# A change to a kernel

A Trainium2 kernel in raw Bass. Each change is traced through the code before it is run; then its result is given, and at the end why.

## The inputs

From the reference program:

~~~python
kernel_name = 'mk_decoder_postln_d4_seqx_r4_43de13'
~~~

The reference program's inputs, by name, type and shape:

~~~text
x: float32 [2, 1024, 256]
ctx_1024: float32 [2, 154, 256]
mask_1xSxS2_ff0: float32 [1, 1024, 154]
L0_attn_Wq: float32 [256, 256]
L0_attn_Wk: float32 [256, 256]
L0_attn_Wv: float32 [256, 256]
L0_attn_Wb: float32 [256, 4]
L0_attn_conv_q: float32 [256, 1, 4]
L0_attn_conv_k: float32 [256, 1, 4]
L0_attn_conv_v: float32 [256, 1, 4]
L0_attn_g: float32 [64]
L0_attn_Wo: float32 [256, 256]
L0_xattn_Wq: float32 [256, 256]
L0_xattn_bq: float32 [256]
L0_xattn_Wk: float32 [256, 16]
L0_xattn_bk: float32 [16]
L0_xattn_Wv: float32 [256, 16]
L0_xattn_bv: float32 [16]
L0_xattn_Wo: float32 [256, 256]
L0_xattn_bo: float32 [256]
L0_ffn_index_b: int32 [512]
L0_ffn_index_t: int32 [512]
L0_ffn_sw1: float32 [128, 256]
L0_ffn_sb1: float32 [128]
L0_ffn_sw2: float32 [128, 256]
L0_ffn_sb2: float32 [128]
L0_ffn_sw3: float32 [256, 128]
L0_ffn_sb3: float32 [256]
L0_ffn_s_ln_g: float32 [128]
L0_ffn_s_ln_b: float32 [128]
L0_ffn_sg_w: float32 [1, 256]
L0_ffn_sg_b: float32 [1]
L0_ffn_eg_w: float32 [8, 256]
L0_ffn_eg_b: float32 [8]
L0_ffn_exp_bias: float32 [8]
L0_ffn_ew1: float32 [8, 128, 256]
L0_ffn_eb1: float32 [8, 128]
L0_ffn_ew2: float32 [8, 128, 256]
L0_ffn_eb2: float32 [8, 128]
L0_ffn_ew3: float32 [8, 256, 128]
L0_ffn_eb3: float32 [8, 256]
L0_ffn_sel_ln_g: float32 [128]
L0_ffn_sel_ln_b: float32 [128]
L1_attn_W_dq: float32 [256, 64]
L1_attn_W_uq: float32 [64, 256]
L1_attn_q_ln_g: float32 [64]
L1_attn_q_ln_b: float32 [64]
L1_attn_W_dkv: float32 [256, 64]
L1_attn_W_ukv: float32 [64, 512]
L1_attn_kv_ln_g: float32 [64]
L1_attn_kv_ln_b: float32 [64]
L1_attn_W_o: float32 [256, 256]
L1_xattn_kernel_q: float32 [1, 1, 256, 256]
L1_xattn_kernel_k: float32 [1, 1, 256, 256]
L1_xattn_kernel_v: float32 [1, 1, 256, 256]
L1_xattn_bias_q: float32 [256]
L1_xattn_bias_k: float32 [256]
L1_xattn_bias_v: float32 [256]
L1_ffn_w_gate: float32 [1024, 256]
L1_ffn_w_up: float32 [1024, 256]
L1_ffn_w_down: float32 [256, 1024]
L2_attn_W_qkv: float32 [768, 256]
L2_attn_W_out: float32 [256, 256]
L2_xattn_Wq: float32 [256, 256]
L2_xattn_bq: float32 [256]
L2_xattn_Wk: float32 [256, 256]
L2_xattn_bk: float32 [256]
L2_xattn_Wv: float32 [256, 256]
L2_xattn_bv: float32 [256]
L2_xattn_Wo: float32 [256, 256]
L2_xattn_bo: float32 [256]
L2_ffn_wqkv: float32 [2, 256, 1536]
L2_ffn_q_scale: float32 [2, 64]
L2_ffn_k_scale: float32 [2, 64]
L2_ffn_wo: float32 [2, 512, 256]
L2_ffn_ln_g: float32 [2, 256]
L2_ffn_ln_b: float32 [2, 256]
L2_ffn_w1: float32 [2, 256, 1364]
L2_ffn_b1: float32 [2, 1364]
L2_ffn_w2: float32 [2, 682, 256]
L2_ffn_b2: float32 [2, 256]
L3_attn_W_in: float32 [256, 1024]
L3_attn_conv_w: float32 [512, 1, 4]
L3_attn_conv_b: float32 [512]
L3_attn_W_out: float32 [512, 256]
L3_xattn_Wq: float32 [256, 256]
L3_xattn_bq: float32 [256]
L3_xattn_Wkv: float32 [256, 512]
L3_xattn_bkv: float32 [512]
L3_xattn_Wo: float32 [256, 256]
L3_xattn_bo: float32 [256]
L3_ffn_Wg: float32 [8, 256]
L3_ffn_W1: float32 [8, 256, 1024]
L3_ffn_b1: float32 [8, 1024]
L3_ffn_W2: float32 [8, 1024, 256]
L3_ffn_b2: float32 [8, 256]
~~~

## The kernel

This version passes the check below. Parts that the changes do not touch are left out, as marked.

~~~python
from contextlib import ExitStack, contextmanager
import numpy as np
import concourse.bass as bass
from concourse import mybir
F32 = mybir.dt.float32
BF16 = mybir.dt.bfloat16
I32 = mybir.dt.int32
U32 = mybir.dt.uint32
ALU = mybir.AluOpType
ACT = mybir.ActivationFunctionType
AX = mybir.AxisListType.X
P = 128
B = 2
S = 1024
D = 256
DC = D // P
TOK = B * S
NT = TOK // P
BLK = 512
# ... lines 20 to 51 left out
def setup(nc, K, w):
    with phase(nc, K.sems, "loaded ones_set masks_set") as (block, s):
        @block.sync
        def _(sp):
            sp.dma_start(K.XT[0][:], w["xT"]).then_inc(s["loaded"], 16)
# ... lines 57 to 60 left out
        def _(pool):
# ... lines 62 to 68 left out
            select(K.ident[:], ALU.is_equal, 0, [[-1, P]], 1, src=ones).then_inc(s["masks_set"], 1)
# ... lines 70 to 84 left out
def finish(nc, K, wt, src, n_k, bias=None, relu=False):
    xo = K.XT[1 - K.cur]
    names = "biased y_done sum_done stats_done std_done recip_done tok_done back_turned copied"
    with ExitStack() as es, phase(nc, K.sems, names) as (block, s):
# ... lines 89 to 146 left out
        def _(pool):
            for t in range(NT) if bias is not None else ():
                pool.tensor_tensor(K.Xtok[:, t, :], K.Xtok[:, t, :], bias, ALU.add).then_inc(s["biased"], 1)
        @block.scalar
        def _(act):
            def normalise(p):
                act.wait_ge(s["recip_done"], p + 1)
                for t in pair(p):
                    tok = K.Xtok[:, t, :]
                    act.activation(tok, tok, ACT.Identity, bias=st[:, t, 2:3], scale=st[:, t, 8:9]).then_inc(s["tok_done"], 1)
# ... lines 157 to 161 left out
            for p in range(NT // 2 + 2):
                if p < NT // 2:
                    act.wait_ge(s["stats_done"], p + 1)
                    act.activation(st[:, 2 * p:2 * p + 2, 8:9], st[:, 2 * p:2 * p + 2, 1:2], ACT.Sqrt, bias=K.eps[:, 0:1]).then_inc(s["std_done"], 1)
# ... lines 166 to 169 left out
    K.cur = 1 - K.cur
def finish_features(nc, K, wt, src, n_k, bias, res):
    xo = K.XT[1 - K.cur]
    with ExitStack() as es, phase(nc, K.sems, "y_done sum_done turned stats_done std_done tok_done back_turned copied") as (block, s):
# ... lines 174 to 213 left out
        def _(dve):
            def add(j, h):
                dve.wait_ge(s["y_done"], DC * j + h + 1)
                y, old, out = K.bank[h][:], res[:, h, j * BLK:(j + 1) * BLK], rT[:, j % 2, h, :]
                dve.scalar_tensor_tensor(out=out, in0=y, scalar=bias[:, h:h + 1], in1=old, op0=ALU.add, op1=ALU.add).then_inc(s["sum_done"], 1)
# ... lines 219 to 245 left out
        def _(act):
            for p in range(NT // 2 + 1):
                if p < NT // 2:
                    act.wait_ge(s["stats_done"], p + 1)
                    act.activation(st[:, 2 * p:2 * p + 2, 8:9], st[:, 2 * p:2 * p + 2, 1:2], ACT.Sqrt, bias=K.eps[:, 0:1]).then_inc(s["std_done"], 1)
# ... lines 251 to 254 left out
    K.cur = 1 - K.cur
def project(nc, K, es, n_m, n_k, wt, src, evac_act, evac_dve, n_blk=NB, loads=(), width=lambda j: BLK):
# ... lines 257 to 305 left out
def copy_to(dst, bias=None, relu=False):
# ... lines 307 to 309 left out
        return act.activation(dst(m, j), src, ACT.Relu if relu else ACT.Identity, bias=bias(m))
# ... lines 311 to 321 left out
def ctx_values(nc, K, V, Wv, bias_row, relu, live=True):
# ... lines 323 to 405 left out
def cross_attention(nc, K, w, pre, scale, alibi=None):
    with ExitStack() as es:
# ... lines 408 to 410 left out
        with ExitStack() as inside:
# ... lines 412 to 416 left out
            with ExitStack() as temp:
# ... lines 418 to 431 left out
                with phase(nc, K.sems, "spread turned out") as (block, s):
# ... lines 433 to 446 left out
                    def _(pe):
                        for n in range(DC * B):
                            pe.wait_ge(s["spread"], n + 1)
                            for i, r in enumerate(PAIR_ROWS):
                                if PKT * n + i >= 8:
                                    pe.wait_ge(s["out"], PKT * n + i - 7)
                                for g in range(PAIRS_C):
                                    last = pe.transpose(K.bank[(PKT * n + i) % 8][0:r, g * P:(g + 1) * P],
                                                        VbT[:, n, g * PK + i * P:g * PK + i * P + r], K.ident[:])
# ... lines 456 to 473 left out
            with phase(nc, K.sems, names) as (block, s):
# ... lines 475 to 481 left out
                def _(pool):
                    def bias(m):
                        if m >= 2:
                            pool.wait_ge(s["min_done"], 3 * B * (m - 1))
                        tt, c, _ = order[B * m]
                        pool.tensor_tensor(bias_of[:, m % 2], middle(alibi[0][:, tt, :], HPC), inner(alibi[1][:, c * HPC:(c + 1) * HPC], CTX), ALU.mult).then_inc(s["biased"], 1)
                    if alibi:
                        bias(0)
                    for n in range(steps):
                        if alibi and n % B == 0 and n // B + 1 < steps // B:
                            bias(n // B + 1)
# ... lines 493 to 497 left out
                def _(pe):
# ... lines 499 to 507 left out
                    def turn(n, g):
                        pe.wait_ge(s["exp_done"], 3 * n + g + 1)
                        for j in range(4 * g, 4 * g + 4):
                            pair, i = divmod(j, PKT)
                            r = PAIR_ROWS[i]
                            last = pe.transpose(sc(n, g)[0:r, (j % 4) * P:(j % 4 + 1) * P], probs(n)[:, pair * PK + i * P:pair * PK + i * P + r], K.ident[:])
                        last.then_inc(s["turned"], 1)
                    def values(n):
# ... lines 516 to 527 left out
                        pe.transpose(K.bank[6 + n % 2][:, P:2 * P], Rx[:, n % 2, :], K.ident[:]).then_inc(s["recip_turned"], 1)
# ... lines 529 to 583 left out
                def _(act):
# ... lines 585 to 594 left out
                    for n in range(steps):
# ... lines 596 to 598 left out
                        for g, (h0, nh) in enumerate(GROUPS):
                            act.wait_ge(s["min_done"], 3 * n + g + 1)
                            for h in range(h0, h0 + nh):
                                p = probs(n)[:, h * CTX:(h + 1) * CTX]
                                src = p if alibi else sc(n, g)[:, (h - h0) * CTX:(h - h0 + 1) * CTX]
                                last = act.activation(p, src, ACT.Exp, bias=st(n, 0)[:, h:h + 1], scale=-1.0, accum_out=st(n, 1)[:, h:h + 1])
# ... lines 605 to 613 left out
        finish(nc, K, lambda k, t: Wo[:, k, :], tile_of_block(OT), DC, bias=bo[:])
# ... lines 615 to 631 left out
        load(nc, K, later=((rel[:], w["L3x_rel"]), (slopes[:], spread(w["L3x_slopes"]))))
# ... lines 633 to 637 left out
def L2_xattn(nc, K, w):
    with ExitStack() as es:
# ... lines 640 to 649 left out
        project(nc, K, es, DC, DC, lambda k, m: Wq[:, k, m * P:(m + 1) * P], block_of(K.XT[K.cur]), a, v)
# ... lines 651 to 659 left out
        with phase(nc, K.sems, "zeroed scored max_done exp_done normed turned probs_out pv_done out") as (block, s):
# ... lines 661 to 664 left out
            def _(pe):
# ... lines 666 to 682 left out
                for t in range(NT):
# ... lines 684 to 688 left out
                    pe.transpose(K.bank[2 + t % 2][:, 0:P], Pr[:, t % 2, 0:P], K.ident[:])
                    pe.transpose(K.bank[2 + t % 2][0:CTX - P, P:2 * P], Pr[:, t % 2, P:CTX], K.ident[:]).then_inc(s["turned"], 1)
# ... lines 691 to 718 left out
            def _(act):
                def exp(t):
# ... lines 721 to 723 left out
                    act.activation(Pr[:, t % 2, :], K.bank[t % 2][:, 0:CTX], ACT.Exp, bias=stat[:, t % 2, 0:1], scale=scale,
# ... lines 725 to 737 left out
        finish(nc, K, lambda k, t: Wo[:, k, :], tile_of_block(OT), DC, bias=bo[:])
def finish_tokens(nc, K, r):
    xo = K.XT[1 - K.cur]
    with ExitStack() as es, phase(nc, K.sems, "stats_done std_done tok_done turned") as (block, s):
# ... lines 742 to 756 left out
        def _(act):
            act.wait_ge(s["stats_done"], 1)
            act.activation(st[:, :, 8:9], st[:, :, 1:2], ACT.Sqrt, bias=K.eps[:, 0:1]).then_inc(s["std_done"], 1)
# ... lines 760 to 763 left out
        def _(pe):
            for t in range(NT):
# ... lines 766 to 768 left out
                for h in range(DC):
                    ins = pe.transpose(K.bank[t % 4][:, h * P:(h + 1) * P], K.Xtok[:, t, h * P:(h + 1) * P], K.ident[:])
                ins.then_inc(s["turned"], 1)
    K.cur = 1 - K.cur
TAPS = 4
# ... lines 774 to 778 left out
def L3_attn(nc, K, w):
    with ExitStack() as es:
        Wout = sbuf(es, nc, "Wout", [P, L3A_M, D])
        Y = sbuf(es, nc, "Y", [P, L3A_M, TOK])
        with ExitStack() as inside:
# ... lines 784 to 786 left out
            H = sbuf(inside, nc, "H", [P, L3A_M, B, TAPS - 1 + S])
# ... lines 788 to 791 left out
            with phase(nc, K.sems, "padded done gated h_done conv_done silu_gated silu_done") as (block, s):
                N = len(steps)
                @block.tensor
                def _(pe):
                    for n, (m, j) in enumerate(steps):
                        if n >= 4:
                            pe.wait_ge(s["h_done"], n - 3)
                        for part in range(2):
                            for k in range(DC):
                                col = (part * L3A_M + m) * P
                                last = pe.matmul(K.bank[2 * (n % 4) + part][:], Win[:, k, col:col + P], K.XT[K.cur][:, k, j * BLK:(j + 1) * BLK],
# ... lines 803 to 805 left out
                def _(act):
                    for n in range(N + 2):
                        if n < N:
                            act.wait_ge(s["done"], n + 1)
                            if n >= 2:
                                act.wait_ge(s["h_done"], n - 1)
# ... lines 812 to 818 left out
                def _(pool):
                    pool.memset(H[:, :, :, 0:TAPS - 1], 0.0).then_inc(s["padded"], 1)
# ... lines 821 to 824 left out
                def _(dve):
                    def gate(n):
# ... lines 827 to 829 left out
                        dve.tensor_tensor(H[:, m, b, TAPS - 1 + o:TAPS - 1 + o + BLK], K.bank[2 * (n % 4)][:], sg[:, n % 2, :],
                                          ALU.mult).then_inc(s["h_done"], 1)
                    dve.wait_ge(s["padded"], 1)
                    gate(0)
                    for n, (m, j) in enumerate(steps):
# ... lines 835 to 837 left out
                        dve.wait_ge(s["h_done"], n + 1)
                        if n >= 2:
                            dve.wait_ge(s["silu_done"], n - 1)
                        dve.tensor_scalar(acc[:, n % 2, :], H[:, m, b, o:o + BLK], cw[:, m, 0:1], cb[:, m:m + 1], ALU.mult, ALU.add)
                        for tap in range(1, TAPS):
                            dve.drain()
                            ins = dve.scalar_tensor_tensor(out=acc[:, n % 2, :], in0=H[:, m, b, o + tap:o + tap + BLK], scalar=cw[:, m, tap:tap + 1],
# ... lines 845 to 848 left out
EXPERTS = 8
INTER = 1024
IC = INTER // P
EW = DC * INTER
SLOT_TILES = (2 * TOK + EXPERTS * (P - 1)) // P
ROUND = 1.5 * 2.0 ** 23
def L3_ffn_layout(i):
    W1, W2 = np.asarray(i["L3_ffn_W1"]), np.asarray(i["L3_ffn_W2"])
    b1 = np.asarray(i["L3_ffn_b1"]).reshape(EXPERTS * IC, P).T
    return {"L3f_Wg": rows(np.asarray(i["L3_ffn_Wg"]).T), "L3f_W1": np.stack([rows(a) for a in W1]), "L3f_W2": np.stack([rows(a) for a in W2]),
# ... lines 859 to 869 left out
def L3_ffn(nc, K, w):
    xT = K.XT[K.cur]
# ... lines 872 to 874 left out
    with ExitStack() as es:
        slot = sbuf(es, nc, "slot_of_token", [P, 2, NT], U32)
        ew = sbuf(es, nc, "weights", [P, 4, NT])
        with ExitStack() as kept:
            W1 = sbuf(kept, nc, "W1", [P, EXPERTS * DC * INTER])
            W2 = sbuf(kept, nc, "W2", [P, EXPERTS * IC * D])
            b1 = sbuf(kept, nc, "b1", [P, EXPERTS * IC])
            token_at = sbuf(kept, nc, "token_at_slot", [P, SLOT_TILES], U32)
            w_at = sbuf(kept, nc, "weights_at", [P, 2, SLOT_TILES], I32)
            route_tokens(nc, K, w, xT, x_rows, W1, W2, b1, weights_in, slot, ew, token_at, w_at)
            run_experts(nc, K, x_rows, y_rows, W1, W2, b1, weights_in, token_at, w_at)
        GT = 4
        names = "gathered0 gathered1 gathered2 gathered3 stats_done std_done normed"
        with ExitStack() as inside, phase(nc, K.sems, names) as (block, s):
            gathered = [s["gathered0"], s["gathered1"], s["gathered2"], s["gathered3"]]
# ... lines 890 to 893 left out
            def _(pool):
                for k, tiles in enumerate(groups):
                    for t in tiles:
                        for i in range(2):
                            pool.indirect_dma_start(out=Y[:, t, i, :], out_offset=None, in_=y_rows[:, :],
                                                    in_offset=bass.IndirectOffsetOnAxis(ap=slot[:, i, t:t + 1], axis=0)).then_inc(gathered[k], 16)
# ... lines 900 to 924 left out
            def _(act):
                for k in range(len(groups)):
                    act.wait_ge(s["stats_done"], k + 1)
                    v = st[:, k * GT:(k + 1) * GT]
                    act.activation(v[:, :, 8:9], v[:, :, 1:2], ACT.Sqrt, bias=K.eps[:, 0:1]).then_inc(s["std_done"], 1)
# ... lines 930 to 936 left out
def route_tokens(nc, K, w, xT, x_rows, W1, W2, b1, weights_in, slot, ew, token_at, w_at):
    PAIRS = 2 * NT
    with ExitStack() as es:
        Wg = sbuf(es, nc, "Wg", [P, DC, EXPERTS])
        b2 = sbuf(es, nc, "b2", [EXPERTS, D])
# ... lines 942 to 945 left out
        L = sbuf(es, nc, "logits", [P, NT, EXPERTS])
        top = sbuf(es, nc, "top", [P, NT, 8])
        at = sbuf(es, nc, "top_index", [P, NT, 8], U32)
        atf = sbuf(es, nc, "top_index_f", [P, NT, 8])
        one = sbuf(es, nc, "one_hot", [P, 2, NT, EXPERTS])
        gates = sbuf(es, nc, "gates", [P, 2, NT, EXPERTS])
        chosen = sbuf(es, nc, "chosen", [P, NT, EXPERTS])
        upto = sbuf(es, nc, "chosen_up_to_tile", [P, 3, NT, EXPERTS])
        tiles = sbuf(es, nc, "tiles_of_expert", [P, 4, EXPERTS])
        sl = sbuf(es, nc, "slots", [P, 3, 2, NT])
        lo_hot = K.XT[1 - K.cur].rearrange("p c t -> p (c t)")[:, 0:PAIRS * P // 2].bitcast(BF16).rearrange("p (n j) -> p n j", j=P)
        hi_hot = sbuf(es, nc, "slot_tile_hot", [P, PAIRS, 2, SLOT_TILES], BF16)
        passed = sbuf(es, nc, "experts_passed", [P, SLOT_TILES, EXPERTS])
        found = sbuf(es, nc, "found", [P, 3, SLOT_TILES])
        gT = sbuf(es, nc, "gatesT", [EXPERTS, 2, P])
        names = "loaded x_stored counted scored ready exp_done gates_done mask_done ranked hot_done found turned turned_out bias_done bias_out"
        with phase(nc, K.sems, names) as (block, s):
            @block.sync
            def _(sp):
# ... lines 965 to 967 left out
                for e in range(EXPERTS):
                    sp.dma_start(W1[:, e * EW:(e + 1) * EW].rearrange("p (k n) -> p k n", k=DC), w["L3f_W1"][e]).then_inc(weights_in, 16)
                    sp.dma_start(W2[:, e * EW:(e + 1) * EW].rearrange("p (m n) -> p m n", m=IC), w["L3f_W2"][e]).then_inc(weights_in, 16)
# ... lines 971 to 977 left out
            def _(pe):
                pe.wait_ge(s["loaded"], 32)
                for t in range(NT):
                    for k in range(DC):
                        ins = pe.matmul(K.bank[0][:, t * EXPERTS:(t + 1) * EXPERTS], xT[:, k, t * P:(t + 1) * P], Wg[:, k, :], start=(k == 0), stop=(k == DC - 1))
# ... lines 983 to 985 left out
                pe.matmul(K.bank[5][:, 0:NT * EXPERTS], K.causal_T[:], m, start=True, stop=True)
                pe.matmul(K.bank[6][:, 0:NT * EXPERTS], K.ones[:, 0:P], m, start=True, stop=True).then_inc(s["ranked"], 1)
                pe.wait_ge(s["gates_done"], 1)
                for t in range(NT):
                    if t >= 2:
                        pe.wait_ge(s["turned_out"], t - 1)
                    pe.transpose(K.bank[1 + t % 2][0:EXPERTS, 0:P], gates[:, 0, t, :], K.ident[:]).then_inc(s["turned"], 1)
# ... lines 993 to 1002 left out
            def _(act):
                act.wait_ge(s["ready"], 1)
                act.activation(ew[:, 1, :], ew[:, 0, :], ACT.Exp).then_inc(s["exp_done"], 1)
                for t in range(NT):
# ... lines 1007 to 1009 left out
                    act.activation(gT[:, t % 2, :], K.bank[1 + t % 2][0:EXPERTS, 0:P], ACT.Copy).then_inc(s["turned_out"], 1)
            @block.vector
            def _(dve):
# ... lines 1013 to 1019 left out
                step(dve.tensor_copy, L[:], K.bank[0][:, 0:NT * EXPERTS].rearrange("p (t e) -> p t e", e=EXPERTS))
# ... lines 1021 to 1023 left out
                for t in range(NT):
                    dve.max_index(at[:, t, :], top[:, t, :], L[:, t, :])
                dve.tensor_tensor(ew[:, 0, :], top[:, :, 1], top[:, :, 0], ALU.subtract).then_inc(s["ready"], 1)
                dve.drain()
                step(dve.tensor_copy, atf[:], at[:])
                for i in range(2):
                    dve.tensor_tensor(one[:, i], middle(num[:, 0:EXPERTS], NT), inner(atf[:, :, i], EXPERTS), ALU.is_equal)
# ... lines 1031 to 1036 left out
                for i in range(2):
                    dve.tensor_tensor(gates[:, i], one[:, i], inner(ew[:, 2 + i, :], EXPERTS), ALU.mult)
# ... lines 1039 to 1042 left out
                dve.tensor_copy(total, K.bank[6][:, 0:NT * EXPERTS].rearrange("p (t e) -> p t e", e=EXPERTS))
                step(dve.tensor_copy, upto[:, 0], K.bank[6][:, 0:NT * EXPERTS].rearrange("p (t e) -> p t e", e=EXPERTS))
# ... lines 1045 to 1055 left out
                while d < EXPERTS:
                    dve.tensor_copy(tiles[:, 1 - c, 0:d], tiles[:, c, 0:d])
                    step(dve.tensor_tensor, tiles[:, 1 - c, d:], tiles[:, c, d:], tiles[:, c, 0:EXPERTS - d], ALU.add)
# ... lines 1059 to 1064 left out
                step(dve.tensor_tensor, end, end, K.bank[5][:, 0:NT * EXPERTS].rearrange("p (t e) -> p t e", e=EXPERTS), ALU.add)
# ... lines 1066 to 1078 left out
                dve.tensor_tensor(lo_hot, middle(num[:], PAIRS), inner(flat(lo), P), ALU.is_equal)
                step(dve.tensor_tensor, hi_hot[:, :, 0], middle(num[:, 0:SLOT_TILES], PAIRS), inner(flat(hi), SLOT_TILES), ALU.is_equal)
                for i in range(2):
                    v = hi_hot[:, i * NT:(i + 1) * NT]
                    dve.tensor_tensor(v[:, :, 1], v[:, :, 0], inner(place[:, 1], SLOT_TILES), ALU.mult)
                dve.drain()
                for i in range(2):
                    v = hi_hot[:, i * NT:(i + 1) * NT]
                    ins = dve.tensor_tensor(v[:, :, 0], v[:, :, 0], inner(place[:, 0], SLOT_TILES), ALU.mult)
                ins.then_inc(s["hot_done"], 1)
                step(dve.tensor_tensor, passed[:], middle(past, SLOT_TILES), inner(num[:, 0:SLOT_TILES], EXPERTS), ALU.is_le)
                step(dve.reduce_sum, found[:, 2], passed[:, :, 0:EXPERTS - 1], AX)
                for i, width in enumerate((EW, IC)):
                    step(dve.tensor_scalar, found[:, i], found[:, 2], float(width), None, ALU.mult)
                dve.tensor_copy(w_at[:], found[:, 0:2])
                dve.wait_ge(s["x_stored"], 16)
                for t in range(NT):
                    dve.wait_ge(s["bias_done"], t + 1)
                    dve.tensor_tensor(K.Xtok[:, t, :], K.bank[3 + t % 2][:, 0:D], K.Xtok[:, t, :], ALU.add).then_inc(s["bias_out"], 1)
                dve.wait_ge(s["found"], 1)
                step(dve.tensor_copy, found[:, 0:2], K.bank[7][:, 0:2 * SLOT_TILES].rearrange("p (a g) -> p a g", a=2))
                step(dve.scalar_tensor_tensor, found[:, 0], found[:, 0], float(P), found[:, 1], ALU.mult, ALU.add)
                dve.tensor_copy(token_at[:], found[:, 0])
def run_experts(nc, K, x_rows, y_rows, W1, W2, b1, weights_in, token_at, w_at):
    HALF = IC // 2
    TURNS = SLOT_TILES // 3
# ... lines 1105 to 1115 stand in the diff
            @block.gpsimd
            def _(pool):
                for g in range(SLOT_TILES):
                    if g >= 3:
                        pool.wait_ge(s["x_turned"], g - 2)
                    pool.indirect_dma_start(out=Xg[:, g % 3, :], out_offset=None, in_=x_rows[:, :],
                                            in_offset=bass.IndirectOffsetOnAxis(ap=token_at[:, g:g + 1], axis=0)).then_inc(gathered[g % 3], 16)
            @block.sync
            def _(sp):
                for q in range(3):
                    sp.sem_inc(stored[q], 16)
                with sp.Fori(0, TURNS) as i:
                    for q in range(3):
                        sp.wait_ge(s["y_out"], i * 3 + q + 4)
                        sp.dma_start(y_rows[bass.ds(i * (3 * P) + q * P, P), :], Yt[:, q, :]).then_inc(stored[q], 16)
                for q in range(3):
                    sp.wait_ge(stored[q], 16 * (TURNS + 1))
            @block.tensor
            def _(pe):
                def expert(i, q):
                    return pe.value_load(w_at[0:1, 0, bass.ds(i * 3 + q, 1)], min_val=0, max_val=(EXPERTS - 1) * EW)
                def turn_x(i, q):
                    pe.wait_ge(gathered[q], i * 16 + 16)
                    pe.wait_ge(s["x_out"], i * 3 + q + 1)
# ... lines 1140 to 1184 stand in the diff
                        tile(i, q, 2)
                for q in range(3):
                    tile(TURNS - 1, q, 2 - q)
# ... lines 1188 to 1218 stand in the diff
                        tile(i, q, 2)
                for q in range(3):
# ... lines 1221 to 1236 stand in the diff
def L1_ffn_layout(i):
    return {"L1f_Wg": rows(np.asarray(i["L1_ffn_w_gate"]).T), "L1f_Wu": rows(np.asarray(i["L1_ffn_w_up"]).T),
            "L1f_Wd": rows(np.asarray(i["L1_ffn_w_down"]).T)}
def L1_ffn(nc, K, w):
    xT = K.XT[K.cur]
    n_w = INNER * D
    with ExitStack() as es:
        r = sbuf(es, nc, "sum", [P, NT, D])
        Wq = [sbuf(es, nc, f"W{n}_int", [P, n_w // P], BF16) for n in "gud"]
        wsc = sbuf(es, nc, "w_scale", [P, 3, 3])
        xsc = sbuf(es, nc, "x_scale", [P, NT, 3])
        XqT = sbuf(es, nc, "XqT", [P, DC, TOK], BF16)
        with ExitStack() as inside:
            W = [sbuf(inside, nc, f"W{n}", [P, n_w // P]) for n in "gud"]
            junk = sbuf(inside, nc, "junk", [P, n_w // P])
            tmp = sbuf(inside, nc, "x_scaled", [P, NT, D])
            xq = sbuf(inside, nc, "xq", [P, 2, D], BF16)
            minus_round = sbuf(inside, nc, "minus_round", [P, 1])
            with phase(nc, K.sems, "loaded summed total stepped constant quantised turned out") as (block, s):
                @block.sync
                def _(sp):
                    for i, n in enumerate(("L1f_Wg", "L1f_Wu", "L1f_Wd")):
                        sp.dma_start(W[i][:], w[n].rearrange("p c n -> p (c n)")).then_inc(s["loaded"], 16)
                @block.scalar
                def _(act):
                    act.wait_ge(s["loaded"], 48)
# ... lines 1263 to 1270 left out
                    for i in range(3):
                        act.wait_ge(s["stepped"], i + 1)
                        act.activation(Wq[i][:], W[i][:], ACT.Identity, bias=minus_round[:, 0:1])
# ... lines 1274 to 1332 left out
        names = "scaled gate_done up_done silu_done h_done hq_done turned turned_out down_done sum_done"
        with phase(nc, K.sems, names) as (block, s):
            hsc = sbuf(es, nc, "h_scale", [P, 2, 4])
            G = sbuf(es, nc, "gate", [P, 2, INNER])
            H = sbuf(es, nc, "h", [P, INNER])
# ... lines 1338 to 1341 left out
            def _(pe):
                def inner_product(t, part):
                    if part == 0 and t >= 2:
                        pe.wait_ge(s["silu_done"], t - 1)
                    if part == 1 and t >= 1:
                        pe.wait_ge(s["h_done"], t)
# ... lines 1348 to 1354 left out
                for t in range(NT):
# ... lines 1356 to 1369 left out
                    ins.then_inc(s["down_done"], 1)
            @block.scalar
            def _(act):
                act.wait_ge(s["scaled"], 1)
                for t in range(NT + 1):
                    if t < NT:
                        act.wait_ge(s["gate_done"], t + 1)
                        if t >= 2:
                            act.wait_ge(s["h_done"], t - 1)
# ... lines 1379 to 1381 left out
                    if t > 0:
                        act.wait_ge(s["turned"], t)
                        if t >= 3:
                            act.wait_ge(s["down_done"], t - 2)
# ... lines 1386 to 1388 left out
            def _(dve):
# ... lines 1390 to 1392 left out
                dve.sem_inc(s["scaled"], 1)
                def total(t):
                    dve.wait_ge(s["down_done"], t + 1)
                    dve.scalar_tensor_tensor(out=r[:, t, :], in0=K.bank[5][:, 0:D], scalar=hsc[:, t % 2, 3:4], in1=K.Xtok[:, t, :],
                                             op0=ALU.mult, op1=ALU.add).then_inc(s["sum_done"], 1)
                for t in range(NT):
                    dve.wait_ge(s["silu_done"], t + 1)
                    dve.wait_ge(s["up_done"], t + 1)
                    for c in range(2):
                        ins = dve.scalar_tensor_tensor(out=H[:, c * BLK:(c + 1) * BLK], in0=K.bank[2 + c][:], scalar=wscale[:, t, 1:2],
                                                       in1=G[:, t % 2, c * BLK:(c + 1) * BLK], op0=ALU.mult, op1=ALU.mult)
                    ins.then_inc(s["h_done"], 1)
# ... lines 1405 to 1407 left out
                    quantise(dve, H[:], H[:], Hq[:, t % 2, :], hsc[:, t % 2, :]).then_inc(s["hq_done"], 1)
# ... lines 1409 to 1417 left out
def L2_attn(nc, K, w):
    xT = K.XT[K.cur]
    NQ = 2 * DC
    with ExitStack() as es:
        Wo = sbuf(es, nc, "Wo", [P, DC, D])
        OT = sbuf(es, nc, "OT", [P, DC, TOK])
        with ExitStack() as inside:
# ... lines 1425 to 1428 left out
            with ExitStack() as inn, phase(nc, K.sems, "done min_done exp_done out") as (block, s):
# ... lines 1430 to 1440 left out
                def _(dve):
                    dve.tensor_copy(same[:].rearrange("p (h d) -> p h d", d=HD), inner(K.head_rows[:], HD))
                    for n in range(len(steps) + 1):
# ... lines 1444 to 1448 left out
                        if n > 0:
# ... lines 1450 to 1457 left out
                            else:
                                dve.sem_inc(s["out"], 1)
# ... lines 1460 to 1497 left out
            with phase(nc, K.sems, "q_spread kv_done kv_out v_spread attn_done attn_out state_out o_done out") as (block, s):
# ... lines 1499 to 1501 left out
                def _(pe):
                    def prepare(n):
# ... lines 1504 to 1509 left out
                        pe.transpose(K.bank[2][:, P:2 * P], KT[:, c, ts], K.ident[:]).then_inc(s["kv_done"], 1)
# ... lines 1511 to 1547 left out
                def _(dve):
# ... lines 1549 to 1558 left out
                    for n in range(steps):
# ... lines 1560 to 1570 left out
                        if t % 8 == 0:
                            dve.sem_inc(s["state_out"], 1)
# ... lines 1573 to 1588 left out
def feature_ln(nc, K, J, n, halves_, src, dst, g, b):
    with ExitStack() as es, phase(nc, K.sems, "mean_done centred squared var_done std_done normed out") as (block, s):
# ... lines 1591 to 1631 left out
        def _(act):
# ... lines 1633 to 1640 left out
            for j in range(n):
# ... lines 1642 to 1646 left out
                act.activation(std[:, j % 2, :], K.bank[2 + j % 2][:], ACT.Sqrt, bias=K.eps[:, 0:1]).then_inc(s["std_done"], 1)
                act.wait_ge(s["normed"], j + 1)
                for h in range(halves_):
                    ins = act.activation(dst(j, h), xc[:, j % 2, h, :], ACT.Identity, scale=g(j)[:, h:h + 1], bias=b(j)[:, h:h + 1])
                ins.then_inc(s["out"], 1)
def feature_ln_rows(nc, K, J, n, halves_, src, dst, g, b):
    with ExitStack() as es, phase(nc, K.sems, "prepared mean_done centred squared var_done std_done recip_done spread normed out") as (block, s):
# ... lines 1654 to 1663 left out
        def _(pe):
# ... lines 1665 to 1682 left out
            for j in range(n):
                if j >= 4:
                    pe.wait_ge(s["normed"], j - 3)
                pe.matmul(K.bank[4 + j % 4][:], K.ident[:, j:j + 1].broadcast_to((P, P)), std[:], start=True, stop=True).then_inc(s["spread"], 1)
# ... lines 1687 to 1701 left out
        def _(act):
# ... lines 1703 to 1711 left out
            act.activation(std[0:n, :], K.bank[2][0:n, :], ACT.Sqrt, bias=K.eps[0:n, 0:1]).then_inc(s["std_done"], 1)
            for j in range(n):
                act.wait_ge(s["normed"], j + 1)
                for h in range(halves_):
                    act.activation(dst(j, h), dst(j, h), ACT.Identity, scale=g(j)[:, h:h + 1], bias=b(j)[:, h:h + 1])
# ... lines 1717 to 1721 left out
    turned = np.roll(np.arange(D).reshape(DC, P), P // 2, axis=1).ravel()
# ... lines 1723 to 1756 left out
def L1_attn(nc, K, w):
    xT = K.XT[K.cur]
    QT_ = S // P
    OT = K.XT[1 - K.cur]
    with ExitStack() as es:
        Wo = sbuf(es, nc, "Wo", [P, DC, D])
        with ExitStack() as inside:
# ... lines 1764 to 1812 left out
            with phase(nc, K.sems, names) as (block, s):
# ... lines 1814 to 1835 left out
                def _(pe):
# ... lines 1837 to 1855 left out
                    def turn(i):
# ... lines 1857 to 1859 left out
                        for kt in range(keys_of(i) // P):
                            ins = pe.transpose(turned[:, kt * P:(kt + 1) * P], Sc[:, i % ROT, kt * P:(kt + 1) * P], K.ident[:])
                        ins.then_inc(s["turned"], 1)
                    def values(quad, part):
# ... lines 1864 to 1879 left out
                        if part == QUAD - 1 and last:
                            pe.wait_ge(s["r_spread"], u + 1)
                            pe.transpose(ob(u)[:, P:2 * P], Rx[:, u % 2, :], K.ident[:]).then_inc(s["r_turned"], 1)
# ... lines 1883 to 1923 left out
                def _(act):
                    def exp(i):
# ... lines 1926 to 1930 left out
                        act.activation(p, p, ACT.Exp, bias=low[:, i % ROT:i % ROT + 1], scale=-1.0, accum_out=sums[:, u % 2, h:h + 1]).then_inc(s["exp_done"], 1)
# ... lines 1932 to 1953 left out
def L0_ffn_layout(i):
    g = lambda n: np.asarray(i["L0_ffn_" + n])
    up = lambda a, sh: np.concatenate([rows(g(a)[e].T) for e in range(L0E)] + [rows(g(sh).T)], axis=2)
# ... lines 1957 to 1986 left out
def L0_ffn(nc, K, w):
    xT = K.XT[K.cur]
    NJ = L0E + 1 + NB
    expert = lambda n: min(n, L0E)
    pool_of_rows = nc.dram_tensor("L0f_rows", [TOK + PICKED, D], F32, kind="Internal").ap()
    with ExitStack() as es:
# ... lines 1993 to 2002 left out
        with ExitStack() as inn:
            W1, W2 = (sbuf(inn, nc, n, [P, DC, (L0E + 1) * P]) for n in ("W1", "W2"))
# ... lines 2005 to 2014 left out
            with ExitStack() as ix, phase(nc, K.sems, "loaded rows_out counted index_done picked turned out") as (block, s):
# ... lines 2016 to 2019 left out
                at = sbuf(ix, nc, "flat_index", [P, PT4], U32)
# ... lines 2021 to 2034 left out
                def _(pool):
# ... lines 2036 to 2039 left out
                    for q in range(PT4):
                        pool.indirect_dma_start(out=Xm[:, q, :], out_offset=None, in_=pool_of_rows[0:TOK, :],
                                                in_offset=bass.IndirectOffsetOnAxis(ap=at[:, q:q + 1], axis=0)).then_inc(s["picked"], 16)
                @block.vector
                def _(dve):
# ... lines 2045 to 2051 left out
                    dve.scalar_tensor_tensor(out=at[:], in0=fc[:, 0], scalar=float(S), in1=fc[:, 1], op0=ALU.mult, op1=ALU.add).then_inc(s["index_done"], 1)
# ... lines 2053 to 2078 left out
            with ExitStack() as up, phase(nc, K.sems, "done silu_done z_done") as (block, s):
# ... lines 2080 to 2093 left out
                def _(act):
                    for n in range(NJ):
# ... lines 2096 to 2098 left out
                        act.activation(sl[:, n % 2, :], K.bank[2 * (n % 4)][:], ACT.Silu, bias=b1[:, expert(n):expert(n) + 1]).then_inc(s["silu_done"], 1)
# ... lines 2100 to 2107 left out
            with ExitStack() as gt, phase(nc, K.sems, "scored biased sigma_done ready weights_done") as (block, s):
# ... lines 2109 to 2111 left out
                at = sbuf(gt, nc, "top_index", [P, PT4, 8], U32)
# ... lines 2113 to 2155 left out
        with ExitStack() as gt, phase(nc, K.sems, "turned turned_out bias_done bias_out done added stats_done std_done stored") as (block, s):
# ... lines 2157 to 2173 left out
            def _(act):
# ... lines 2175 to 2177 left out
                act.activation(st[:, :, 8:9], st[:, :, 1:2], ACT.Sqrt, bias=K.eps[:, 0:1]).then_inc(s["std_done"], 1)
# ... lines 2179 to 2208 left out
        with phase(nc, K.sems, "stored gathered") as (block, s):
# ... lines 2210 to 2213 left out
            def _(pool):
                pool.wait_ge(s["stored"], 16)
                for t in range(NT):
                    pool.indirect_dma_start(out=K.Xtok[:, t, :], out_offset=None, in_=pool_of_rows[:, :],
                                            in_offset=bass.IndirectOffsetOnAxis(ap=home[:, t:t + 1], axis=0)).then_inc(s["gathered"], 16)
# ... lines 2219 to 2228 left out
def L0_attn(nc, K, w):
    xT = K.XT[K.cur]
    with ExitStack() as es:
# ... lines 2232 to 2234 left out
        with ExitStack() as q_life:
# ... lines 2236 to 2240 left out
            with ExitStack() as inn:
# ... lines 2242 to 2350 left out
                with ExitStack() as nn, phase(nc, K.sems, "squared summed root recip") as (block, s):
# ... lines 2352 to 2363 left out
                    def _(dve):
# ... lines 2365 to 2370 left out
                        dve.sem_inc(s["recip"], 1)
# ... lines 2372 to 2387 left out
            with ExitStack() as inn:
# ... lines 2389 to 2396 left out
                with phase(nc, K.sems, names) as (block, s):
                    a_done, m_ready, x_done = (s["a_done0"], s["a_done1"]), (s["m_ready0"], s["m_ready1"]), (s["x_done0"], s["x_done1"])
                    x_out, y_done = (s["x_out0"], s["x_out1"]), (s["y_done0"], s["y_done1"])
                    ROUNDS = NT // (2 * GT)
                    @block.tensor
                    def _(pe):
# ... lines 2403 to 2420 left out
                        for r in range(ROUNDS):
                            for u in range(2):
                                a_of(r, u)
                            for lv in range(1, LEVELS):
# ... lines 2425 to 2429 left out
                                for u in range(2):
                                    pe.wait_ge(x_out[u], r * (LEVELS - 1) + lv)
# ... lines 2432 to 2437 left out
                    def _(act):
                        for r in range(ROUNDS):
# ... lines 2440 to 2445 left out
                            for lv in range(1, LEVELS):
                                for u in range(2):
                                    act.wait_ge(x_done[u], r * (LEVELS - 1) + lv)
                                    act.activation(X[:, u], bank4(u, 0), ACT.Copy).then_inc(x_out[u], 1)
                    @block.vector
                    def _(dve):
                        for r in range(ROUNDS):
                            for u in range(2):
# ... lines 2454 to 2460 left out
                                dve.tensor_tensor(M[:, u], four(K.ident[:]), M[:, u], ALU.subtract).then_inc(m_ready[u], 1)
# ... lines 2462 to 2560 left out
            with ExitStack() as inn, phase(nc, K.sems, "d_done o_done squared summed root scaled o_normed turned out") as (block, s):
# ... lines 2562 to 2610 left out
                def _(act):
# ... lines 2612 to 2617 left out
                    act.activation(ms[:], ms[:], ACT.Sqrt, scale=1.0 / (D // L0H), bias=K.eps[:, 0:1]).then_inc(s["root"], 1)
# ... lines 2619 to 2625 left out
HIDP = 6 * P
# ... lines 2627 to 2909 left out
def L2_ffn(nc, K, w):
    x0, x1 = K.XT[K.cur], K.XT[1 - K.cur]
    with ExitStack() as es:
# ... lines 2913 to 2924 left out
        for l in range(L2D):
# ... lines 2926 to 2953 left out
            with ExitStack() as ff:
                W2 = sbuf(ff, nc, "W2", [P, HIDP // P, D])
                b2 = sbuf(ff, nc, "b2", [P, DC])
                GT = sbuf(ff, nc, "GT", [P, HIDP // P, TOK])
                with ExitStack() as inn:
                    W1 = sbuf(inn, nc, "W1", [P, DC, 2 * HIDP])
# ... lines 2960 to 2969 left out
                    with phase(nc, K.sems, "done gelu_done out") as (block, s):
# ... lines 2971 to 2981 left out
                        def _(act):
                            for n, (m, j) in enumerate(steps):
# ... lines 2984 to 2986 left out
                                act.activation(ge[:, n % 2, :], K.bank[2 * (n % 4) + 1][:], ACT.Gelu, bias=b1[:, HC + m:HC + m + 1]).then_inc(s["gelu_done"], 1)
                        @block.vector
                        def _(dve):
                            for n, (m, j) in enumerate(steps):
                                dve.wait_ge(s["gelu_done"], n + 1)
# ... lines 2992 to 3006 left out
        K = Fixed()
        K.sems, K.cur = [], 0
        K.out, K.stored = out, nc.alloc_semaphore("stored")
        K.late, K.late_count = nc.alloc_semaphore("late_weights"), 0
        K.XT = [sbuf(es, nc, f"XT{i}", [P, DC, TOK])[:] for i in range(2)]
        K.Xtok = sbuf(es, nc, "Xtok", [P, NT, D])
        K.ctxT = sbuf(es, nc, "ctxT", [P, DC, B, 256])
        K.ones = sbuf(es, nc, "ones", [P, 8 * P])
        K.ident = sbuf(es, nc, "ident", [P, P])
        K.identb = sbuf(es, nc, "identb", [P, P], BF16)
        K.causal_T = sbuf(es, nc, "causal_T", [P, P])
        K.head_cols = sbuf(es, nc, "head_cols", [P, 8, P])
        K.head_rows = sbuf(es, nc, "head_rows", [P, 8])
        K.above = sbuf(es, nc, "above", [P, P], BF16)
        K.below = sbuf(es, nc, "below", [P, P], BF16)
        K.live_keys = sbuf(es, nc, "live_keys", [P, 1])
        K.eps = sbuf(es, nc, "eps", [P, 1])
        K.psum = es.enter_context(nc.psum_tensor("psum", [P, 8, BLK], F32))
        K.bank = [K.psum[:, i, :] for i in range(8)]
# ... lines 3026 to 3058 left out
~~~

## The check

Each version is built for the chip and then run in the instruction-level simulator with its race detector on. The run must end, and the outputs must be finite and agree with the reference within bounds. A version can fail by a data race, a semaphore race, a deadlock, NaN or inf, wrong values, a read of memory that it has not written, or a refusal by the build. The simulator fills memory that was never written with NaN and refuses most reads of bytes that still belong to an earlier tile.

## Change 1, to the kernel above

~~~diff
--- before.py
+++ after.py
@@ -1105,11 +1105,10 @@
     with ExitStack() as es:
         Xg = sbuf(es, nc, "x_gathered", [P, 3, D])
         XgT = sbuf(es, nc, "x_gatheredT", [P, 3, DC, P])
-        H = K.XT[0][:, 0, 0:INTER]
-        HT = K.XT[1][:, 0, 0:INTER].rearrange("p (m t) -> p m t", m=IC)
+        HT = K.XT[1].rearrange("p c t -> p (c t)")[:, 0:3 * INTER].rearrange("p (q m t) -> p q m t", q=3, m=IC)
         Yt = sbuf(es, nc, "y", [P, 3, D])
         bt = sbuf(es, nc, "b1_of_tile", [P, 3, IC])
-        names = "gathered0 gathered1 gathered2 stored0 stored1 stored2 x_turned x_out b_set h_done h_out turned gelu_done down_done y_out"
+        names = "gathered0 gathered1 gathered2 stored0 stored1 stored2 x_turned x_out b_set h_done gelu_done down_done y_out"
         with phase(nc, K.sems, names) as (block, s):
             gathered = [s["gathered0"], s["gathered1"], s["gathered2"]]
             stored = [s["stored0"], s["stored1"], s["stored2"]]
@@ -1140,45 +1139,32 @@
                     for k in range(DC):
                         ins = pe.transpose(K.bank[7][:, k * P:(k + 1) * P], Xg[:, q, k * P:(k + 1) * P], K.ident[:])
                     ins.then_inc(s["x_turned"], 1)
-                def up(i, q, part, at):
+                def up(i, q, at):
                     pe.wait_ge(s["x_out"], i * 3 + q + 2)
-                    pe.wait_ge(s["h_out"], i * 6 + 2 * q + part + 1)
-                    for k in range(DC):
-                        ins = pe.matmul(K.bank[part][:], XgT[:, q, k, :], W1[:, bass.ds(at + (k * INTER + part * BLK), BLK)], start=(k == 0), stop=(k == DC - 1))
-                    ins.then_inc(s["h_done"], 1)
-                def turn_h(i, q, part):
-                    pe.wait_ge(s["h_out"], i * 6 + 2 * q + part + 3)
-                    pe.wait_ge(s["gelu_done"], i * 6 + 2 * q + part + 1)
-                    for m in range(HALF):
-                        c = part * HALF + m
-                        ins = pe.transpose(K.bank[2 + part][:, m * P:(m + 1) * P], H[:, c * P:(c + 1) * P], K.ident[:])
-                    ins.then_inc(s["turned"], 1)
+                    for part in range(2):
+                        pe.wait_ge(s["gelu_done"], i * 6 + 2 * q + part + 1)
+                        for m in range(HALF):
+                            for k in range(DC):
+                                ins = pe.matmul(K.bank[2 * q + part][:, m * P:(m + 1) * P], W1[:, bass.ds(at + (k * INTER + (part * HALF + m) * P), P)],
+                                                XgT[:, q, k, :], start=(k == 0), stop=(k == DC - 1))
+                        ins.then_inc(s["h_done"], 1)
                 def down(i, q, at):
-                    pe.wait_ge(s["y_out"], i * 3 + q + 1)
+                    pe.wait_ge(s["y_out"], i * 3 + q + 3)
                     for c in range(IC):
                         if c % HALF == 0:
-                            pe.wait_ge(s["gelu_done"], i * 6 + 2 * q + c // HALF + 3)
-                        ins = pe.matmul(K.bank[4 + q][:, 0:D], HT[:, c, :], W2[:, bass.ds(at + c * D, D)], start=(c == 0), stop=(c == IC - 1))
+                            pe.wait_ge(s["gelu_done"], i * 6 + 2 * q + c // HALF + 7)
+                        ins = pe.matmul(K.bank[6][:, 0:D], HT[:, q, c, :], W2[:, bass.ds(at + c * D, D)], start=(c == 0), stop=(c == IC - 1))
                     ins.then_inc(s["down_done"], 1)
                 def tile(i, q, ahead):
-                    nq, ni = (q + 1) % 3, (i if q < 2 else i + 1)
-                    at_next = expert(ni, nq) if ahead >= 1 else None
                     if ahead >= 1:
-                        up(ni, nq, 0, at_next)
-                    turn_h(i, q, 0)
-                    if ahead >= 1:
-                        up(ni, nq, 1, at_next)
-                    turn_h(i, q, 1)
+                        nq, ni = (q + 1) % 3, (i if q < 2 else i + 1)
+                        up(ni, nq, expert(ni, nq))
                     if ahead >= 2:
                         turn_x(i if q < 1 else i + 1, (q + 2) % 3)
                     down(i, q, expert(i, q))
-                pe.sem_inc(s["turned"], 2)
-                pe.sem_inc(s["down_done"], 1)
                 turn_x(0, 0)
                 pe.wait_ge(weights_in, 16 * (2 * EXPERTS + 1))
-                at = expert(0, 0)
-                for part in range(2):
-                    up(0, 0, part, at)
+                up(0, 0, expert(0, 0))
                 turn_x(0, 1)
                 with pe.Fori(0, TURNS - 1) as i:
                     for q in range(3):
@@ -1188,31 +1174,24 @@
             @block.vector
             def _(dve):
                 dve.sem_inc(s["x_out"], 1)
-                dve.sem_inc(s["h_out"], 2)
                 dve.sem_inc(s["y_out"], 3)
                 def x_out(i, q):
                     dve.wait_ge(s["x_turned"], i * 3 + q + 1)
                     dve.tensor_copy(XgT[:, q], K.bank[7][:, 0:D].rearrange("p (k t) -> p k t", k=DC)).then_inc(s["x_out"], 1)
-                def h_out(i, q, part):
-                    dve.wait_ge(s["turned"], i * 6 + 2 * q + part + 1)
-                    dve.wait_ge(s["h_done"], i * 6 + 2 * q + part + 1)
-                    dve.tensor_copy(H[:, part * BLK:(part + 1) * BLK], K.bank[part][:]).then_inc(s["h_out"], 1)
-                def hidden_out(i, q):
-                    h_out(i, q, 0)
+                def bias(i, q):
                     at = dve.value_load(w_at[0:1, 1, bass.ds(i * 3 + q, 1)], min_val=0, max_val=(EXPERTS - 1) * IC)
                     dve.tensor_scalar(bt[:, q], b1[:, bass.ds(at, IC)], 0.0, None, ALU.add).then_inc(s["b_set"], 1)
-                    h_out(i, q, 1)
                 def tile(i, q, ahead):
                     if ahead >= 1:
-                        hidden_out(i if q < 2 else i + 1, (q + 1) % 3)
+                        bias(i if q < 2 else i + 1, (q + 1) % 3)
                     if ahead >= 2:
                         x_out(i if q < 1 else i + 1, (q + 2) % 3)
-                    dve.wait_ge(s["down_done"], i * 3 + q + 2)
+                    dve.wait_ge(s["down_done"], i * 3 + q + 4)
                     dve.wait_ge(stored[q], i * 16 + 16)
-                    dve.tensor_copy(Yt[:, q], K.bank[4 + q][:, 0:D]).then_inc(s["y_out"], 1)
+                    dve.tensor_copy(Yt[:, q], K.bank[6][:, 0:D]).then_inc(s["y_out"], 1)
                 x_out(0, 0)
                 dve.wait_ge(weights_in, 16 * (2 * EXPERTS + 1))
-                hidden_out(0, 0)
+                bias(0, 0)
                 x_out(0, 1)
                 with dve.Fori(0, TURNS - 1) as i:
                     for q in range(3):
@@ -1221,16 +1200,17 @@
                     tile(TURNS - 1, q, 2 - q)
             @block.scalar
             def _(act):
-                act.sem_inc(s["gelu_done"], 2)
+                act.sem_inc(s["gelu_done"], 6)
+                act.sem_inc(s["down_done"], 3)
                 with act.Fori(0, TURNS) as i:
                     for q in range(3):
+                        act.wait_ge(s["down_done"], i * 3 + q + 1)
+                        act.wait_ge(s["b_set"], i * 3 + q + 1)
                         for part in range(2):
-                            act.wait_ge(s["down_done"], i * 3 + q + 1)
-                            act.wait_ge(s["b_set"], i * 3 + q + 1)
-                            act.wait_ge(s["turned"], i * 6 + 2 * q + part + 3)
+                            act.wait_ge(s["h_done"], i * 6 + 2 * q + part + 1)
                             for m in range(HALF):
                                 c = part * HALF + m
-                                ins = act.activation(HT[:, c, :], K.bank[2 + part][:, m * P:(m + 1) * P], ACT.Gelu, bias=bt[:, q, c:c + 1])
+                                ins = act.activation(HT[:, q, c, :], K.bank[2 * q + part][:, m * P:(m + 1) * P], ACT.Gelu, bias=bt[:, q, c:c + 1])
                             ins.then_inc(s["gelu_done"], 1)
 INNER = 1024
 QCLIP = 1e-5
~~~

### Trace

1. Hunks in order.
 - Buffers: `H` on `K.XT[0]` is removed. `HT` becomes three slots over columns 0:3072 of flattened `K.XT[1]`. Semaphores `h_out` and `turned` are dropped.
 - PE: `up` now produces the hidden layer already transposed, in banks 2q+part. `turn_h` is gone. `down` uses bank 6 only, with new thresholds. The two `pe.sem_inc` lines are gone.
 - DVE: `h_out`/`hidden_out` become `bias`. The wait on `down_done` becomes +4, and the copy reads bank 6.
 - ACT: it seeds `gelu_done` with 6 and `down_done` with 3, waits on `h_done`, and reads banks 2q+part into `HT[:, q, c, :]`.

2. Shapes. `K.XT[1]` is [128, 2, 2048], which flattens to 4096 columns, so 3*INTER = 3072 fits. The split is q=3, m=8, t=128. The flattening form is the one `lo_hot` uses. Slot q covers 1024q to 1024q+1023, so slots are disjoint.

3. Is anything live in columns 1024:3072 of `K.XT[1]`? `lo_hot` covers 2048 fp32 columns of `K.XT[1 - K.cur]` and serves only `route_tokens`. `xT` is read there by the logits matmul. The residual goes through `K.Xtok`, and `run_experts` receives no `xT`. The body of `phase` is left out, so its closing barrier is not visible. A further order does show: ACT's first HT write needs `b_set`, which DVE issues after its own work in the previous phase, including the wait on `found`. The gather that feeds the first tile also needs `token_at`. Later readers of XT after the experts are partly left out, though the printed last phase of `L3_ffn` gathers into `Y`.

4. Mathematics of `up`. A matmul computes lhsT.T @ rhs. The stationary operand is W1[input 128, 128 hidden columns] and the moving one is XgT[input, tokens]. The output is [hidden, tokens], 128 columns. The W1 column is at + k*1024 + (part*4+m)*128, agreeing with the DMA layout `(k n)` per expert. The largest end is 7*2048 + 1024 + 1024 = 16384, exactly the width of W1. Bias `bt[:, q, c:c+1]` has hidden on partitions, as b1's reshape(..., P).T gives. Gelu output [hidden, token] is the lhsT `down` needs, giving [token, D]. All values have a correct counterpart.

5. Accumulation bits. In one bank, m=0 runs k=0,1, then m=1 starts with `start=True`. By the Trainium skill's PSUM page this clears bits over the whole bank, not data. Group m=0 is already complete, and no group is reopened, so its sums stay. Bank 6 has one group of eight matmuls, started at c=0. A stationary operand with a runtime offset is new: earlier only the moving side had one. SBUF start, unit step, fp32 and 128 columns remain legal; the Trainium skill states no ban on a register-held start there. Sixteen offsets are formed in `up` against four before; the register allocator's capacity is not shown.

6. Number tiles T = 3i+q. Banks 0 to 5: `up` waits `gelu_done >= 2T+part+1`. With seed 6, gelu of tile U part p brings 6+2U+p+1. For T=0 the threshold 1 is met by the seed. For T=3 part 0 it is 7, meaning gelu(0, part 0) is complete. For T=38 part 1 it is 78, meaning gelu(35, part 1). That matches the bank reuse distance of three. ACT waits `h_done >= 2T+part+1`, which `up` brings on its last matmul of the part, so ACT never reads a bank still being written. PE moves meanwhile to another bank.

7. HT slots. ACT waits `down_done >= T+1`; with seed 3, down(U) brings U+4. T=3 needs 4, so down(0) has finished reading slot 0; T=38 needs 39, down(35). `down` waits `gelu_done >= 2T+c//HALF+7`: T=0 needs 7 then 8, exact.

8. Bank 6, single-buffered. `down` waits `y_out >= T+3`; seed 3, copy U brings U+4. T=0 passes on the seed, T=1 needs 4, the copy of tile 0. DVE waits `down_done >= T+4`, exactly down(T). Both directions are closed. Bank 7: `turn_x` waits `x_out >= T+1`, covering the previous copy.

9. `bt` no longer follows any `h_out` wait. Can bias(T+1) overwrite `bt` while gelu(T-2) reads it? Before it, DVE's tile(T-1) waited `down_done >= T+3`, so down(T-1) is complete, which itself waited for gelu(T-1). ACT is strict FIFO, so gelu(T-2) is earlier, and down(T-2) had waited on it as well. For T=2: bias(3) rewrites bt[0] after down(1). Ordered.

10. XgT also lost DVE's wait on `h_done`. x_out(T+2) rewrites the slot read by up(T-1). The chain is up(T-1) `h_done`, ACT, `gelu_done`, down(T-1), `down_done`, DVE's previous tile. For T=1, x_out(3) rewrites slot 0 after down(0). Closed by semaphores throughout.

11. `down_done` is now raised by two engines. Could PE's increment substitute for ACT's seed? The first down needs `gelu_done >= 7`. The seed gives only 6, and the seventh comes from an ACT activation issued after `act.sem_inc(s["down_done"], 3)` and after ACT's wait `down_done >= 1`. So the seed precedes every PE increment, and DVE's threshold 4 means seed plus down(0) alone. For `gelu_done`, only ACT raises it.

12. Liveness, start: PE up(0) needs x_out 2, turn_x(1) needs x_out 2; up(1) and turn_x(2) need 3, which DVE gives without waiting on `down`; down(0) needs gelu 8, ACT needs b_set 1. All are supplied. Middle, T=10: up(11) needs gelu(8) and x_out(11), done in DVE tile 9 before its y copy. End: `ahead` is 2, 1, 0; tile 38 calls only down. ups total 39, gelus 13*3*2 = 78. No cycle, and no count is left over. `Yt` is kept by `stored[q]`, and SP's +4 is unchanged.

13. Weighing: no certain fault appears. The riskiest access is PE's rewrite of banks 2q+part after ACT's read, closed by `pe.wait_ge(s["gelu_done"], i * 6 + 2 * q + part + 1)`. What remains open is the two-engine `down_done` and the runtime-offset stationary operand in the builder. The forecast is a pass.

Verdict before the run: it passes the check (chance of passing: 84 in 100).

### Result

The version was refused by the build.

~~~text
AssertionError: a register-held lhsT / LDWEIGHTS address is not supported with float32 operands
  line 885, in L3_ffn: run_experts(nc, K, x_rows, y_rows, W1, W2, b1, weights_in, token_at, w_at)
  line 1132, in run_experts: @block.tensor
  line 1167, in _: up(0, 0, expert(0, 0))
  line 1148, in up: ins = pe.matmul(K.bank[2 * q + part][:, m * P:(m + 1) * P], W1[:, bass.ds(at + (k * INTER + (part * HALF + m) * P), P)],
~~~

## Trying a fix

The build refuses a float32 `lhsT` whose address is held in a register. In `up`, the change made `W1[:, bass.ds(at + ...)]` the stationary operand, and `at` comes from `pe.value_load`; before, `W1` was the moving operand. Step 5 noticed the new form but called it legal. `down` keeps its register offset on the moving `W2`, so it has no such slip. A repair that keeps float32 operands has to give `up` the expert's weights at a fixed address, since swapping the operands back would bring the transposes back. `K.XT[0]` no longer holds `H`, and one half of it is exactly EW = 2048 columns. DVE, which already reads `b1` at a register offset, can fill it. The copy needs a semaphore towards PE and a wait until the previous tile's `up` has read the slot.

~~~diff
--- before.py
+++ after.py
@@ -1106,8 +1106,9 @@
         Xg = sbuf(es, nc, "x_gathered", [P, 3, D])
         XgT = sbuf(es, nc, "x_gatheredT", [P, 3, DC, P])
+        Wt = K.XT[0][:, 0, 0:EW]
         HT = K.XT[1].rearrange("p c t -> p (c t)")[:, 0:3 * INTER].rearrange("p (q m t) -> p q m t", q=3, m=IC)
         Yt = sbuf(es, nc, "y", [P, 3, D])
         bt = sbuf(es, nc, "b1_of_tile", [P, 3, IC])
-        names = "gathered0 gathered1 gathered2 stored0 stored1 stored2 x_turned x_out b_set h_done gelu_done down_done y_out"
+        names = "gathered0 gathered1 gathered2 stored0 stored1 stored2 x_turned x_out w_set b_set h_done gelu_done down_done y_out"
         with phase(nc, K.sems, names) as (block, s):
             gathered = [s["gathered0"], s["gathered1"], s["gathered2"]]
@@ -1140,5 +1141,6 @@
                         ins = pe.transpose(K.bank[7][:, k * P:(k + 1) * P], Xg[:, q, k * P:(k + 1) * P], K.ident[:])
                     ins.then_inc(s["x_turned"], 1)
-                def up(i, q, at):
+                def up(i, q):
+                    pe.wait_ge(s["w_set"], i * 3 + q + 1)
                     pe.wait_ge(s["x_out"], i * 3 + q + 2)
                     for part in range(2):
@@ -1146,5 +1148,6 @@
                         for m in range(HALF):
                             for k in range(DC):
-                                ins = pe.matmul(K.bank[2 * q + part][:, m * P:(m + 1) * P], W1[:, bass.ds(at + (k * INTER + (part * HALF + m) * P), P)],
+                                col = k * INTER + (part * HALF + m) * P
+                                ins = pe.matmul(K.bank[2 * q + part][:, m * P:(m + 1) * P], Wt[:, col:col + P],
                                                 XgT[:, q, k, :], start=(k == 0), stop=(k == DC - 1))
                         ins.then_inc(s["h_done"], 1)
@@ -1159,5 +1162,5 @@
                     if ahead >= 1:
                         nq, ni = (q + 1) % 3, (i if q < 2 else i + 1)
-                        up(ni, nq, expert(ni, nq))
+                        up(ni, nq)
                     if ahead >= 2:
                         turn_x(i if q < 1 else i + 1, (q + 2) % 3)
@@ -1165,5 +1168,5 @@
                 turn_x(0, 0)
                 pe.wait_ge(weights_in, 16 * (2 * EXPERTS + 1))
-                up(0, 0, expert(0, 0))
+                up(0, 0)
                 turn_x(0, 1)
                 with pe.Fori(0, TURNS - 1) as i:
@@ -1179,4 +1182,7 @@
                     dve.wait_ge(s["x_turned"], i * 3 + q + 1)
                     dve.tensor_copy(XgT[:, q], K.bank[7][:, 0:D].rearrange("p (k t) -> p k t", k=DC)).then_inc(s["x_out"], 1)
+                def stage(i, q):
+                    at = dve.value_load(w_at[0:1, 0, bass.ds(i * 3 + q, 1)], min_val=0, max_val=(EXPERTS - 1) * EW)
+                    dve.tensor_copy(Wt, W1[:, bass.ds(at, EW)]).then_inc(s["w_set"], 1)
                 def bias(i, q):
                     at = dve.value_load(w_at[0:1, 1, bass.ds(i * 3 + q, 1)], min_val=0, max_val=(EXPERTS - 1) * IC)
@@ -1184,4 +1190,6 @@
                 def tile(i, q, ahead):
                     if ahead >= 1:
+                        dve.wait_ge(s["h_done"], i * 6 + 2 * q + 2)
+                        stage(i if q < 2 else i + 1, (q + 1) % 3)
                         bias(i if q < 2 else i + 1, (q + 1) % 3)
                     if ahead >= 2:
@@ -1192,4 +1200,5 @@
                 x_out(0, 0)
                 dve.wait_ge(weights_in, 16 * (2 * EXPERTS + 1))
+                stage(0, 0)
                 bias(0, 0)
                 x_out(0, 1)
~~~

Every `lhsT` in the expert phase now has a static address. For tile T, `w_set >= T+1` orders the copy before `up`, and `h_done >= 2T+2` orders `up(T)` before the copy for T+1. `up(T)` needs only DVE work of earlier tiles, so no cycle arises. No SBUF is added, and the semaphore list stays shorter than the original. Remaining risks are a second build limit on DVE register operands, a late reader of `K.XT[0]`, and a fault in the untested semaphore counts. Chance of passing: 83 in 100.

The patched version passed the check.

The run confirms that the builder accepts the static `Wt` slices and that the copy passes in the simulator with `w_set` and `h_done`; the patched version was not run on a chip. That no later reader needs the columns of `K.XT[0]` that `Wt` overwrites rests on this run, because some of the lines that could read them are left out. The patch cures the fault for the check and keeps the transposed hidden layer. It gives up reading `W1` in place: with one slot, `up` of the next tile waits for a copy that itself waits for the previous `up`.

## Why change 1 failed

The deciding rule comes from the builder: it takes a float32 stationary operand only at a static address, while a register-held start is accepted on the moving side. The kernel before the change kept inside that rule because `XgT[:, q, k, :]` and `HT[:, c, :]` were the stationary operands, both static, and every expert slice of `W1` and `W2` was moving.

On a chip. The build refuses this version, so no program exists and nothing reaches a chip.

The trace in hindsight. Step 5 found the right operand and closed it wrongly: "A stationary operand with a runtime offset is new" was followed by "remain legal". Not having found a rule was taken as permission, and fp32 was listed as legal by itself, not weighed together with the register-held start. The printed code offered the warning: the passing kernel put every `bass.ds` expert slice of `up` and `down` on the moving side, and `W1` is allocated with no BF16 argument.

Step 13 listed the operand among what remained open, yet ranked a bank rewrite as the riskiest access, so the doubt hardly moved the forecast. The counts in steps 6 to 12 recount correctly: 39 tiles, 78 gelus, threshold 78 at tile 38. The refused version never ran them; the patched version keeps those waits, adds two, and passed.

To carry over. When a change swaps the two matmul operands or gives lhsT a new address, check lhsT for a register-held start (`bass.ds` on a loaded value) together with its dtype. With float32 operands the build refuses it, although a register-held slice of the same tensor was accepted as the moving operand.
